# A change to a kernel

A Trainium2 kernel in raw Bass. Each change is traced through the code before it is run; then its result is given, and at the end why.

## The inputs

The reference program's inputs, by name, type and shape:

~~~text
L0_attn_x: float32 [4, 1024, 128]
L0_attn_W_in: float32 [128, 512]
L0_attn_conv_w: float32 [256, 4]
L0_attn_conv_b: float32 [256]
L0_attn_W_xproj: float32 [256, 40]
L0_attn_W_dt: float32 [8, 256]
L0_attn_b_dt: float32 [256]
L0_attn_A_log: float32 [256, 16]
L0_attn_D: float32 [256]
L0_attn_W_out: float32 [256, 128]
L0_ffn_wg: float32 [128, 8]
L0_ffn_w1: float32 [8, 128, 512]
L0_ffn_b1: float32 [8, 512]
L0_ffn_w2: float32 [8, 512, 128]
L0_ffn_b2: float32 [8, 128]
L1_attn_Wq: float32 [128, 128]
L1_attn_Wk: float32 [128, 128]
L1_attn_Wv: float32 [128, 128]
L1_attn_Wo: float32 [128, 128]
L1_attn_Wf1: float32 [128, 8]
L1_attn_Wf2: float32 [8, 128]
L1_attn_Wg1: float32 [128, 8]
L1_attn_Wg2: float32 [8, 128]
L1_attn_norm_weight: float32 [128]
L1_ffn_phi_w: float32 [2048, 128]
L1_ffn_phi_b: float32 [2048]
L1_ffn_expert_w: float32 [64, 128, 128]
L1_ffn_expert_b: float32 [64, 128]
~~~

## The kernel

This version passes the check below. Parts that the changes do not touch are left out, as marked.

~~~python
from contextlib import ExitStack
import numpy as np
import concourse.bass as bass
from concourse import mybir
F32 = mybir.dt.float32
BF16 = mybir.dt.bfloat16
U32 = mybir.dt.uint32
ALU = mybir.AluOpType
ACT = mybir.ActivationFunctionType
AX = mybir.AxisListType.X
P = 128
CHUNK = 512
EPS = 1e-5
LOWEST = -3.0e38
BATCH, TIME, D = 4, 1024, 128
TOKENS = BATCH * TIME
TILES = TOKENS // P
PER_BATCH = TIME // P
HALVES = TIME // CHUNK
CHUNKS = TOKENS // CHUNK
PER_CHUNK = CHUNK // P
E, K, H = 8, 2, 512
HB = H // P
CAP = K * (TOKENS // E)
SLOTS = E * CAP
ROW = D + 1
# ... lines 27 to 30 left out
CONV_PAD = DCONV - 1
HEADS, HD = 16, 8
NEXP, PSLOT = 64, 32
SOFT = NEXP * PSLOT
ST = SOFT // P
EPT = P // PSLOT
NH = NEXP // 2
UNITS = 2 * TILES
RING = 4
HW = SOFT // 2
GROUP = 4
PUT = 8
ENGINES = 5
KEPT = (0, 2, 3, 5)
GROUPS = BATCH * DT
# ... lines 46 to 52 stand in the diff
        sems = {}
        def sem(name):
            if name not in sems:
                sems[name] = ctx.enter_context(nc.semaphore(name))
            return sems[name]
        def ds(start, size):
            return bass.ds(start, size)
        def repeat(eng, n, body):
            body(0, True)
            with eng.Fori(1, n) as i:
                body(i, False)
        X = sb("X", [P, TILES, D])
        XN = sb("XN", [P, TILES, ROW])
        XT = sb("XT", [P, BATCH, CONV_PAD + TIME])
        ps = ctx.enter_context(nc.psum_tensor("ps", [P, 8, CHUNK], F32))
        loads = [[], []]
        def resident(name, shape, src, dt=F32):
            t = sb("c_" + name, shape, dt)
            full = t[tuple(slice(None) for _ in shape)]
            loads[name not in ("ident", "rev", "wg", "row_id")].append((full, src))
            return t
        ident = resident("ident", [P, P], a["k_ident"])
# ... lines 75 to 78 left out
        b2 = resident("b2", [P, E, D], a["L0_ffn_b2"].partition_broadcast(P))
# ... lines 80 to 87 left out
        W_out = resident("W_out", [P, DT, D], a["L0_attn_W_out"].rearrange("(k p) n -> p k n", p=P))
        phiT = sb("c_phiT", [P, SOFT])
        phi_bc = resident("phi_bc", [P, ST], a["h_phi_b"])
        same_p = resident("same_p", [P, P], a["k_same_p"])
        Wq = resident("Wq", [P, D], a["L1_attn_Wq"])
        Wk = resident("Wk", [P, D], a["L1_attn_Wk"])
        Wv = resident("Wv", [P, D], a["L1_attn_Wv"])
        Wo = resident("Wo", [P, D], a["L1_attn_Wo"])
        Wf1 = resident("Wf1", [P, HD], a["L1_attn_Wf1"])
        Wg1 = resident("Wg1", [P, HD], a["L1_attn_Wg1"])
        Wf2 = resident("Wf2", [HD, D], a["L1_attn_Wf2"])
        Wg2 = resident("Wg2", [HD, D], a["L1_attn_Wg2"])
# ... lines 100 to 108 left out
        zero = sb("zero", [P, ROW])
# ... lines 110 to 112 left out
        phi_b3 = sb("phi_b3", [3, SOFT], BF16)
# ... lines 114 to 116 left out
        stage = sb("stage", [P, HALVES, CHUNK])
        ARENA = 120 * 256
        arena = sb("arena", [P, ARENA])
        class Cut:
            def __init__(self):
                self.at = 0
            def __call__(self, shape, dt=F32):
                n = int(np.prod(shape))
                words = n if dt != BF16 else (n + 1) // 2
                words = (words + 7) // 8 * 8
                assert self.at + words <= ARENA, (self.at + words, ARENA)
                t = arena[:, self.at:self.at + words]
                self.at += words
                if dt != F32:
                    t = t.bitcast(dt)
                t = t[:, 0:n]
                if len(shape) == 2:
                    t = t.rearrange("p (a b) -> p a b", b=shape[1])
                if len(shape) == 3:
# ... lines 136 to 150 stand in the diff
        dtile = cut([EC, PER_CHUNK, ROW])
        dT = cut([EC, CHUNK])
        hT = cut([EC, HB, CHUNK])
        yo = cut([EC, PER_CHUNK, D])
        yg = cut([TILES, K, D])
        g8 = [cut([TILES, E]) for _ in range(3)]
        g1 = [cut([TILES]) for _ in range(10)]
        mask = cut([K, TILES * E], BF16)
        run = [cut([K * TILES * E]) for _ in range(3)]
        g64 = [cut([K * TILES]) for _ in range(8)]
        gate = cut([K, TILES])
        rank = cut([K, TILES])
        put_at = cut([K * TILES], U32)
        empty = cut([PER_CHUNK])
        y_at = cut([EC * PER_CHUNK], U32)
        assert cut.at <= setup_at, (cut.at, setup_at)
        cut = Cut()
# ... lines 168 to 172 left out
        pre = cut.at
# ... lines 174 to 176 left out
        cut.at = pre
# ... lines 178 to 181 left out
        cut.at = pre
# ... lines 183 to 189 left out
        cut = Cut()
# ... lines 191 to 203 left out
        cut = Cut()
        We = cut([NEXP, D])
        Yt = cut([ST, D])
# ... lines 207 to 209 left out
        combine_at = cut.at
        eb = cut([ST, D])
        slots_at = cut.at
        slotX = cut([SOFT])
        slotA = cut([SOFT])
        slotB = cut([SOFT])
        assert cut.at - combine_at == ST * CHUNK
        cut.at = combine_at
        Ec_odd = cut([ST, CHUNK])
        Ec = [cut([ST, CHUNK]), Ec_odd]
        cut.at = NEXP * D
# ... lines 221 to 223 left out
        assert cut.at <= combine_at
        cut.at = slots_at
# ... lines 226 to 232 left out
        flat = arena[:, 0:NEXP * D]
        t8 = flat[:, 0:4096].rearrange("p (a b) -> p a b", b=CHUNK)
        t4 = flat[:, 4096:6144].rearrange("p (a b) -> p a b", b=CHUNK)
        t2 = flat[:, 6144:7168].rearrange("p (a b) -> p a b", b=CHUNK)
        t1 = flat[:, 7168:7680]
        Rz = flat[:, 7680:8192]
        def pbank(i, n=1):
            return ps[:, i, :] if n == 1 else ps[:, i:i + n, :].rearrange("p a b -> p (a b)")
        def over(t, n):
            return t.unsqueeze(2).to_broadcast([t.shape[0], t.shape[1], n])
        def below(i, n):
            return isinstance(i, int) and i < n
        def dispatch_loop(eng, units):
            units(0)
            units(1)
            with eng.Fori(2, UNITS // RING - 1) as i:
                units(i)
# ... lines 250 to 256 stand in the diff
                eng.nop(nofuse=True)
        def tap(d, h, j):
            return u_pad[:, d, CHUNK * h + j:CHUNK * (h + 1) + j]
        class Chain:
            def __init__(self, eng, name):
                self.eng, self.sem, self.n = eng, sem(name), 0
            def __call__(self, ins):
                self.n += 1
                ins.then_inc(self.sem, 1)
                self.eng.wait_ge(self.sem, self.n)
        def unit(g):
            return g // (DT * DS), g // DS % DT, g % DS
        block = ctx.enter_context(nc.Block())
        @block.sync
        def _(sp_):
            for b in range(BATCH):
                sp_.dma_start(X[:, PER_BATCH * b:PER_BATCH * (b + 1), :],
# ... lines 274 to 289 stand in the diff
                    sp_.dma_start(w1s[:, b, :], a["L0_ffn_w1"][ds(e, 1), :, :].rearrange("a d h -> (a d) h"))\
                        .then_inc(sem(f"w_in{b}"), 16)
                    sp_.dma_start(w2s[:, b, :, :], a["L0_ffn_w2"][ds(e, 1), :, :].rearrange("a (k p) d -> p (a k) d", p=P))\
# ... lines 293 to 298 stand in the diff
                    for p in range(2):
                        for c in range(EC):
                            if not (first and p == 0):
                                sp_.wait_ge(sem("d_T"), 16 * m + 4 * i + 2 * p + c - 1)
                                sp_.wait_ge(sem("y_at"), 16 * m + 4 * i + 2 * p + c - 1)
                            sp_.dma_start(dtile[:, c, :, :], dsp[:, ds(4 * i + 2 * p + c, 1), :, :].rearrange("p a j d -> p (a j) d"))\
                                .then_inc(sem(f"d_in{c}"), 16)
                        if not (first and p == 0) and not (last and p == 1):
                            sp_.wait_ge(sem("l2"), 16 * m + 4 * i + 2 * p)
                            weights(2 * i + p + 1, 1 - p)
                pair(0, True)
                with sp_.Fori(1, E // 2 - 1) as i:
                    pair(i, False)
                pair(E // 2 - 1, False, True)
                for c in range(EC):
                    sp_.wait_ge(sem(f"y_put{c}"), 16 * PER_CHUNK * E * (m + 1))
                yv = ytok[m].rearrange("(t p q) d -> p t q d", p=P, q=K)
                for g in range(TILES // GROUP):
                    sp_.dma_start(yg[:, GROUP * g:GROUP * (g + 1), :, :], yv[:, GROUP * g:GROUP * (g + 1), :, :])\
# ... lines 318 to 324 stand in the diff
            sp_.wait_ge(sem("stored"), 16 * CHUNKS)
            sp_.wait_ge(sem("pre_all"), 1)
            for g in range(SCANS):
                b, d, n = unit(g)
                if g >= NB:
                    sp_.wait_ge(sem("dBu"), g + 1 - NB)
                sp_.dma_start(Bs[:, g % NB, :], bvals[n, TIME * b:TIME * (b + 1)].partition_broadcast(P)).then_inc(sem(f"row_in{g % NB}"), 16)
            sp_.wait_ge(sem("ysum"), SCANS)
            sp_.dma_start(phiT[:, :], a["h_phi_wT"]).then_inc(sem("consts1"), 16)
            stage_end(sp_, 2)
            experts(1, 2)
            def soft(k, last=False):
                sp_.dma_start(We, a["L1_ffn_expert_w"].rearrange("n d h -> d n h")).then_inc(sem("we"), 16)
                ebs = a["L1_ffn_expert_b"].rearrange("(s j) h -> j s h", j=EPT)
                for j in range(EPT):
                    sp_.dma_start(eb[PSLOT * j:PSLOT * (j + 1), :, :], ebs[j].partition_broadcast(PSLOT))\
                        .then_inc(sem("we"), 16)
                if not last:
                    stage_end(sp_, k + 1)
            soft(3)
            sp_.dma_start(head_sum, a["k_head_sum"]).then_inc(sem("head_sum"), 16)
            stage_end(sp_, 5)
            soft(5, True)
            for c in range(CHUNKS):
                sp_.wait_ge(sem("s_add"), CHUNKS + c + 1)
                sp_.dma_start(out.rearrange("b (j p) d -> p (b j) d", p=P)[:, 4 * c:4 * (c + 1), :], X[:, 4 * c:4 * (c + 1), :])\
                    .then_inc(sem("stored"), 16)
            sp_.wait_ge(sem("stored"), 2 * 16 * CHUNKS)
        @block.gpsimd
        def _(pool):
            pool.memset(onesb[:, :], 1.0).then_inc(sem("ones"), 1)
# ... lines 356 to 364 stand in the diff
                        if q and t % PUT == 0:
                            hold(pool, sem("second"), TILES // PUT * m + t // PUT + 1)
                        pool.indirect_dma_start(
                            disp[m], bass.IndirectOffsetOnAxis(ap=put_at[:, q * TILES + t:q * TILES + t + 1], axis=0),
                            XN[:, t, :], None, bounds_check=SLOTS - 1, oob_is_err=False)\
                            .then_inc(sem(f"put{t // PUT}"), 16)
                pool.wait_ge(sem("ytok_zero"), 16 * (m + 1))
                def store(i, first):
                    for c in range(EC):
                        hold(pool, sem("y_out"), 16 * m + EC * i + c + 1)
                        for j in range(PER_CHUNK):
                            pool.indirect_dma_start(
                                ytok[m], bass.IndirectOffsetOnAxis(ap=y_at[:, PER_CHUNK * c + j:PER_CHUNK * c + j + 1], axis=0),
                                yo[:, c, j, :], None, bounds_check=K * TOKENS - 1, oob_is_err=False)\
                                .then_inc(sem(f"y_put{c}"), 16)
                repeat(pool, E, store)
                pool.wait_ge(sem("gates"), m + 1)
                for g in range(TILES // GROUP):
                    hold(pool, sem(f"got{g}"), 16 * (m + 1))
                    group = slice(GROUP * g, GROUP * (g + 1))
                    pool.tensor_tensor(yg[:, group, :, :], yg[:, group, :, :],
                                       gate[:, :, group].rearrange("p q t -> p t q").unsqueeze(3).to_broadcast([P, GROUP, K, D]),
                                       ALU.mult).then_inc(sem("gated"), 1)
                    hold(pool, sem("gated"), 8 * m + g + 1)
                    pool.tensor_tensor(yg[:, group, 0, :], yg[:, group, 0, :], yg[:, group, 1, :], ALU.add)\
                        .then_inc(sem("y_sum"), 1)
                stage_end(pool, k + 1)
            experts(0, 0)
            def input_term(g):
# ... lines 394 to 398 left out
                pool.tensor_tensor(w[g % NW], dtu[:, g // DS % 2, :], Bs[:, g % NB, :], ALU.mult).then_inc(sem("dBu"), 1)
            def output_term(g):
                hold(pool, sem("scan"), g + 1)
                hold(pool, sem("Cs"), g // 2 + 1)
                pool.tensor_tensor(w[g % NW], w[g % NW], Cs[:, g // 2 % 2, :], ALU.mult).then_inc(sem("hC_odd"), 1)
# ... lines 404 to 412 left out
            stage_end(pool, 2)
            experts(1, 2)
            def soft(s, k):
                base = UNITS * s
                def normalise(u, r):
# ... lines 418 to 420 left out
                    pool.tensor_tensor(Dd[:, r, :].rearrange("p (n q) -> p n q", q=PSLOT),
                                       Ed[:, r, :].rearrange("p (n q) -> p n q", q=PSLOT),
                                       over(rD[:, r, :], PSLOT), ALU.mult).then_inc(sem("Dd"), 1)
                def shift(u, r):
# ... lines 425 to 427 left out
                    pool.tensor_tensor(Ed[:, r, :].rearrange("p (n q) -> p n q", q=PSLOT),
                                       Lc[:, r, :].rearrange("p (n q) -> p n q", q=PSLOT),
                                       over(mD[:, r, :], PSLOT), ALU.subtract).then_inc(sem("Es"), 1)
# ... lines 431 to 439 left out
                if s == 0:
                    stage_end(pool, k + 1)
            soft(0, 3)
            def gla(b, first):
                for v in range(HD):
                    hold(pool, sem("kv_scan"), HD * b + v + 1)
                    pool.tensor_tensor(kv[:, v % NKV, :], q_s[:, ds(b, 1), :].rearrange("p a t -> p (a t)"), kv[:, v % NKV, :],
                                       ALU.mult).then_inc(sem("qS"), 1)
            repeat(pool, BATCH, gla)
            stage_end(pool, 5)
            soft(1, 5)
        @block.scalar
        def _(act):
            chain = Chain(act, "act_chain")
# ... lines 454 to 456 left out
                act.activation(ln_s[:, 6, ds(4 * c, 4)], ln_s[:, 5, ds(4 * c, 4)], ACT.Ln).then_inc(sem("ln_ln"), 1)
                hold(act, sem("ln_ln"), 8 * n + c + 1)
                act.activation(ln_s[:, 7, ds(4 * c, 4)], ln_s[:, 6, ds(4 * c, 4)], ACT.Exp, scale=-0.5)\
                    .then_inc(sem("ln_rstd"), 1)
            def ln_copies(n, b, h, bank):
                c = 2 * b + h
                if n in KEPT:
                    hold(act, sem("ln_x"), 8 * n + c + 1)
                    act.activation(XN[:, ds(4 * c, 4), 0:D], stage[:, h, :].rearrange("p (j d) -> p j d", d=D),
                                   ACT.Copy).then_inc(sem("ln_keep"), 1)
                hold(act, sem("ln_T"), 8 * n + c + 1)
                act.activation(XT[:, ds(b, 1), CONV_PAD + CHUNK * h:CONV_PAD + CHUNK * (h + 1)].rearrange("p a t -> p (a t)"),
                               pbank(bank), ACT.Copy).then_inc(sem("ln_XT"), 1)
            for c in range(CHUNKS):
                ln_scale(0, c)
# ... lines 472 to 478 stand in the diff
                if m == 0:
                    act.wait_ge(sem("consts1"), 16 * len(loads[1]))
                    chain(act.activation(A_neg[:, :, :], A_log[:, :, :], ACT.Exp))
                    chain(act.activation(A_neg[:, :, :], A_neg[:, :, :], ACT.Copy, scale=-1.0))
                def evac_T(v, c):
                    hold(act, sem("d_T"), v + 1)
                    act.activation(dT[:, c, :], pbank(c), ACT.Copy).then_inc(sem("dT"), 1)
                base = 16 * m
                evac_T(base, 0)
                def chunks(i, first, last=False):
                    for p in range(2):
                        for c in range(EC):
                            v = base + 4 * i + 2 * p + c
                            for hb in (0, 2):
                                hold(act, sem("l1"), HB * v + hb + 1)
# ... lines 494 to 508 left out
                stage_end(act, k + 1)
# ... lines 510 to 591 left out
            stage_end(act, 2)
            experts(1, 2)
            def soft(s, k):
# ... lines 595 to 600 left out
                def copy_xn(t, r):
                    if not below(t, 2):
                        hold(act, sem("slotX"), base + 2 * t - 2)
                    act.activation(xns[:, r, :], XN[:, ds(t, 1), 0:D].rearrange("p a d -> p (a d)"),
# ... lines 605 to 638 left out
                for h in range(2):
                    hold(act, sem("slot_v"), 2 * s + h + 1)
                    chain(act.activation(slotB[:, 1024 * h:1024 * (h + 1)], pbank(4 + 2 * h, 2), ACT.Ln, bias=eps[:, :]))
# ... lines 642 to 649 left out
                def exp_T(v, c, first, before=None, beside=None, at=0):
                    for t in range(ST):
                        if beside and t == at:
                            beside()
                        if before and t == ST - 4:
                            ln_scale(4, 2 * before[0] + before[1])
                        hold(act, sem("LT"), ST * v + t + 1)
# ... lines 657 to 669 left out
                exp_T(base, 0, True, beside=slots_tanh, at=12)
                hold(act, sem("Yt"), 4 * (s + 1))
                exp_T(base + 1, 1, True, beside=lambda: finish(base), at=9)
# ... lines 673 to 689 left out
                if s == 0:
                    stage_end(act, k + 1)
# ... lines 692 to 727 left out
            stage_end(act, 5)
            soft(1, 5)
        @block.vector
        def _(dve):
            chain = Chain(dve, "dve_chain")
            dve.memset(zero[:, :], 0.0).then_inc(sem("zeroed"), 1)
            chain(dve.memset(XT[:, :, 0:CONV_PAD], 0.0))
            def ln_statistics(n, c):
# ... lines 736 to 742 left out
                two_mean, gap, m2, gap2, var0, var, _, _, mean = (ln_s[:, j, ds(4 * c, 4)] for j in range(9))
                dve.tensor_tensor(two_mean, even(1), odd(1), ALU.add)
                dve.tensor_tensor(gap, even(1), odd(1), ALU.subtract)
                dve.tensor_tensor(m2, even(2), odd(2), ALU.add).then_inc(sem("ln_step"), 1)
                dve.wait_ge(sem("ln_step"), 3 * v + 2)
                dve.scalar_tensor_tensor(gap2, gap, 0.25, gap, ALU.mult, ALU.mult)
                dve.tensor_scalar(mean, two_mean, 0.5, None, ALU.mult)
                dve.tensor_scalar(var0, m2, 1.0 / D, EPS, ALU.mult, ALU.add).then_inc(sem("ln_step"), 1)
                dve.wait_ge(sem("ln_step"), 3 * v + 3)
                dve.tensor_tensor(var, var0, gap2, ALU.add).then_inc(sem("ln_var"), 1)
            def ln_apply(n, c, h):
                v = 8 * n + c
                dve.wait_ge(sem("ln_rstd"), v + 1)
                if not (isinstance(v, int) and v < 2):
                    dve.wait_ge(sem("ln_T"), v - 1)
                    if n in KEPT and not (isinstance(c, int) and c < 2):
                        dve.wait_ge(sem("ln_keep"), 8 * KEPT.index(n) + c - 1)
                for j in range(PER_CHUNK):
                    t = 4 * c + j
                    ins = dve.tensor_scalar(stage[:, h, D * j:D * (j + 1)], X[:, ds(t, 1), :].rearrange("p a d -> p (a d)"),
                                            ln_s[:, 8, ds(t, 1)], ln_s[:, 7, ds(t, 1)], ALU.subtract, ALU.mult)
                ins.then_inc(sem("ln_x"), 1)
            for c in range(CHUNKS):
                if c % 2 == 0:
                    dve.wait_ge(sem(f"row_in{c // 2}"), 16)
                ln_statistics(0, c)
                if c:
                    ln_apply(0, c - 1, (c - 1) % 2)
            ln_apply(0, CHUNKS - 1, 1)
            dve.wait_ge(sem("consts0"), 16 * len(loads[0]))
            chain(dve.tensor_copy(tri[:, :], tri_f))
            def derive():
                dve.wait_ge(sem("consts1"), 16 * len(loads[1]))
                for d in range(DT):
                    dve.tensor_scalar(diag_D[:, d, :], ident[:, :], D_skip[:, d:d + 1], None, ALU.mult)
                dve.tensor_copy(W_bc3[:, :, 96:96 + RANK], W_x[:, :, 0:RANK])
                for j in range(3):
                    dve.tensor_copy(W_bc3[:, :, 32 * j:32 * (j + 1)], W_x[:, :, RANK:RANK + 32])
                for dst, src in ((identb, ident[:, :]), (row32, row32_f)):
# ... lines 782 to 799 stand in the diff
                revb = rev[:, :].unsqueeze(1).to_broadcast([P, TILES, E])
                m1, m2, d21, e2, den, gt1, gt2 = g1[0], g1[1], g1[4], g1[5], g1[6], g1[7], g1[8]
                incl, loc, tmp = run
                place, ok, lc, base, slot, far = (g.rearrange("p (a b) -> p a b", b=TILES) for g in g64[0:6])
                wide = TILES * E
                chain(dve.tensor_copy(XN[:, :, D], row_id[:, :]))
                for q, top in enumerate((m1, m2)):
                    src = lg if q == 0 else g8[2]
                    mq = mask[:, q, :].rearrange("p (t e) -> p t e", e=E)
                    chain(dve.tensor_reduce(top, src, AX, ALU.max))
                    chain(dve.tensor_tensor(g8[0], src, over(top, E), ALU.is_equal))
                    chain(dve.tensor_tensor(g8[1], g8[0], revb, ALU.mult))
                    chain(dve.tensor_reduce(rank[:, q, :], g8[1], AX, ALU.max))
                    chain(dve.tensor_tensor(mq, g8[1], over(rank[:, q, :], E), ALU.is_equal))
                    dve.nop().then_inc(sem("masks"), 1)
                    if q == 0:
                        chain(dve.scalar_tensor_tensor(g8[2], mq, LOWEST, lg, ALU.mult, ALU.add))
                    else:
                        dve.tensor_tensor(d21, m2, m1, ALU.subtract).then_inc(sem("g_diff"), 1)
                    dve.wait_ge(sem("counts"), 2 * m + q + 1)
                    at = slice(wide * q, wide * (q + 1))
# ... lines 821 to 823 left out
                    for e in range(E):
                        ins = dve.tensor_tensor_scan(iv[:, :, e], ones64[:, 0:before], tv[:, :, e], 0.0, ALU.mult, ALU.add)
                    chain(ins)
                    chain(dve.tensor_tensor(tmp[:, at], incl[:, at], pbank(6)[:, at], ALU.subtract))
                    chain(dve.tensor_tensor(loc[:, at], tmp[:, at], pbank(5)[:, at], ALU.add))
                    chain(dve.tensor_tensor(tmp[:, at], loc[:, at], mask[:, q, :], ALU.mult))
                    chain(dve.tensor_reduce(place[:, q, :], tmp[:, at].rearrange("p (t e) -> p t e", e=E), AX, ALU.add))
                    dve.tensor_scalar(ok[:, q, :], place[:, q, :], CAP + 0.5, None, ALU.is_lt)
                    dve.tensor_scalar(lc[:, q, :], place[:, q, :], float(CAP), -1.0, ALU.min, ALU.add)
                    chain(dve.tensor_scalar(base[:, q, :], rank[:, q, :], -float(CAP), float(SLOTS), ALU.mult, ALU.add))
                    dve.tensor_tensor(slot[:, q, :], base[:, q, :], lc[:, q, :], ALU.add)
                    chain(dve.tensor_scalar(far[:, q, :], ok[:, q, :], -FAR, FAR, ALU.mult, ALU.add))
                    dve.tensor_tensor(put_at[:, TILES * q:TILES * (q + 1)], far[:, q, :], slot[:, q, :], ALU.add)\
                        .then_inc(sem("slots"), 1)
                dve.wait_ge(sem("g_exp"), m + 1)
                chain(dve.tensor_scalar(den, e2, 1.0, None, ALU.add))
                chain(dve.reciprocal(gt1, den))
                chain(dve.tensor_tensor(gt2, e2, gt1, ALU.mult))
                for q, g in enumerate((gt1, gt2)):
                    chain(dve.scalar_tensor_tensor(gate[:, q, :], g, 0.5, ok[:, q, :], ALU.mult, ALU.mult))
                dve.nop().then_inc(sem("gates"), 1)
                if m == 0:
                    derive()
                for g in range(TILES // PUT):
                    dve.wait_ge(sem(f"put{g}"), 16 * PUT * (K * m + 1))
                    ids = XN[:, PUT * g:PUT * (g + 1), D]
                    dve.tensor_scalar(ids, ids, 1.0, None, ALU.add).then_inc(sem("second"), 1)
                sbase = 16 * m
                def places(v, c, loaded, used):
                    rows = dtile[:, c, :, D]
# ... lines 854 to 858 left out
                    dve.tensor_scalar(empty, rows, 0.5, FAR, ALU.is_lt, ALU.mult).then_inc(sem("empty"), 1)
                    dve.wait_ge(sem("empty"), v + 1)
                    dve.scalar_tensor_tensor(y_at[:, PER_CHUNK * c:PER_CHUNK * (c + 1)], rows, -1.0, empty, ALU.add, ALU.add)\
                        .then_inc(sem("y_at"), 1)
                def chunks(i, first):
                    for p in range(2):
                        for c in range(EC):
                            r = 4 * i + 2 * p + c
                            v = sbase + r
                            for hb in (1, 3):
                                dve.wait_ge(sem("l1"), HB * v + hb + 1)
                                dve.tensor_scalar(hT[:, c, hb, :], pbank(2 + hb),
                                                  b1[:, ds(2 * i + p, 1), hb:hb + 1].rearrange("p a b -> p (a b)"), 0.0,
                                                  ALU.add, ALU.max).then_inc(sem("hT_dve"), 1)
# ... lines 873 to 876 left out
                def add_bias(v, c, e, stored):
# ... lines 878 to 880 left out
                    dve.tensor_tensor(yo[:, c, :, :], pbank(6 + c).rearrange("p (j d) -> p j d", d=D),
                                      b2[:, ds(e, 1), :].to_broadcast([P, PER_CHUNK, D]), ALU.add).then_inc(sem("y_out"), 1)
                repeat(dve, E // 2, chunks)
                add_bias(sbase + 15, 1, E - 1, 8 * m + 7)
                for grp in range(TILES // GROUP):
                    dve.wait_ge(sem("y_sum"), 8 * m + grp + 1)
                    xb = X[:, GROUP * grp:GROUP * (grp + 1), :]
                    chain(dve.tensor_tensor(xb, xb, yg[:, GROUP * grp:GROUP * (grp + 1), 0, :], ALU.add))
# ... lines 889 to 892 left out
                stage_end(dve, k + 1)
            experts(0, 0)
            chain(dve.memset(u_pad[:, :, 0:CONV_PAD], 0.0))
            dve.nop().then_inc(sem("u_padded"), 1)
            def split_bc(v, b, h):
# ... lines 898 to 901 left out
                dve.tensor_tensor(bcf[0:96, :], pbank(6 + h)[0:96, :], S[0:96, :], ALU.subtract).then_inc(sem("bc_rest"), 1)
# ... lines 903 to 906 left out
                dve.tensor_tensor(S[64:96, :], bcf[64:96, :], bcm[64:96, :], ALU.subtract).then_inc(sem("BCs"), 1)
            def project(b, first):
                for h in range(HALVES):
                    v = 2 * b + h
                    for j in range(1, DCONV):
                        for d in range(DT):
                            dve.wait_ge(sem(f"tap{d}"), 3 * v + j)
                            dve.scalar_tensor_tensor(cacc[:, d, :], tap(d, h, j), conv_w[:, d, j:j + 1], cacc[:, d, :],
                                                     ALU.mult, ALU.add).then_inc(sem(f"conv{d}" if j == DCONV - 1 else f"tap{d}"), 1)
# ... lines 916 to 919 left out
            def deltas(b, first):
                for h in range(HALVES):
                    v = 2 * b + h
                    for d in range(DT):
                        dve.wait_ge(sem("sp1"), DT * v + d + 1)
                        dve.tensor_scalar(sp_relu[:, h, d, :], pbank(DT * h + d), b_dt[:, d:d + 1], 0.0, ALU.add, ALU.max)\
# ... lines 926 to 928 left out
                    for d in range(DT):
                        dve.tensor_tensor(dlt[d][:, ds(b * TIME + CHUNK * h, CHUNK)], sp_relu[:, h, d, :], sp_ln[:, h, d, :],
                                          ALU.add).then_inc(sem("delta"), 1)
# ... lines 932 to 937 left out
            dve.nop().then_inc(sem("pre_all"), 1)
            def steps_times_u(q):
# ... lines 940 to 942 left out
                dve.tensor_tensor(dtu[:, q % 2, :], dlt[d][:, TIME * b:TIME * (b + 1)], uc[:, d, b, :], ALU.mult)\
                    .then_inc(sem("dtu"), 1)
            def scan(g):
                dve.wait_ge(sem("dA"), g + 1)
                dve.wait_ge(sem("dBu"), g + 1)
                dve.tensor_tensor_scan(w[g % NW], pbank(2 + 2 * (g % 2), 2), w[g % NW], 0.0, ALU.mult, ALU.add)\
                    .then_inc(sem("scan"), 1)
            def output_term(g):
                dve.wait_ge(sem("scan"), g + 1)
                dve.wait_ge(sem("bc"), g + 2)
                dve.tensor_tensor(w[g % NW], w[g % NW], pbank(0, 2), ALU.mult).then_inc(sem("hC_even"), 1)
            def gated(q):
                b, d = q // DT, q % DT
                dve.wait_ge(sem("ysum"), DS * (q + 1))
                dve.tensor_tensor(uc[:, d, b, :], pbank(6, 2), zs[:, d, b, :], ALU.mult).then_inc(sem("yz"), 1)
# ... lines 958 to 970 left out
            for c in range(CHUNKS):
                dve.wait_ge(sem("m_out"), c + 1)
                xb = X[:, 4 * c:4 * (c + 1), :]
                chain(dve.tensor_tensor(xb, xb, pbank(c % 4).rearrange("p (j d) -> p j d", d=D), ALU.add))
                dve.nop().then_inc(sem("m_add"), 1)
# ... lines 976 to 979 left out
            stage_end(dve, 2)
            experts(1, 2)
            def soft(s, k):
# ... lines 983 to 991 left out
                def sums(u, r):
                    dve.wait_ge(sem("Ed"), u + 1)
                    dve.tensor_reduce(sD[:, r, :], Ed[:, r, :].rearrange("p (n q) -> p n q", q=PSLOT), AX, ALU.add)\
# ... lines 995 to 1010 left out
                chain(dve.tensor_tensor(mxC[:, 0, :, :], mxC[:, 0, :, :], mxC[:, 1, :, :], ALU.max))
                chain(dve.tensor_scalar(mCs[:, :, 0:PSLOT], mxC[:, 0, :, :], -1.0, None, ALU.mult))
                dve.scalar_tensor_tensor(mCs[:, :, PSLOT:2 * PSLOT], mxC[:, 0, :, :], -1.0, mCs[:, :, 0:PSLOT],
                                         ALU.mult, ALU.subtract).then_inc(sem("mCs"), 1)
                for h in range(2):
                    dve.wait_ge(sem("slot_m"), 2 * s + h + 1)
                    dve.tensor_tensor(slotA[:, 1024 * h:1024 * (h + 1)], slotX[:, 1024 * h:1024 * (h + 1)], pbank(2 * h, 2),
                                      ALU.subtract).then_inc(sem("slot_c"), 1)
                for h in range(2):
                    dve.wait_ge(sem("slot_r"), 2 * s + h + 1)
                    dve.tensor_tensor(slotA[:, 1024 * h:1024 * (h + 1)], slotA[:, 1024 * h:1024 * (h + 1)],
                                      slotB[:, 1024 * h:1024 * (h + 1)], ALU.mult).then_inc(sem("slot_n"), 1)
                for g in range(4):
# ... lines 1024 to 1026 left out
                    dve.tensor_tensor(Yt[:, 4 * g:4 * (g + 1), :], pbank(4 + g).rearrange("p (s h) -> p s h", h=D),
                                      eb[:, 4 * g:4 * (g + 1), :], ALU.add).then_inc(sem("Yt"), 1)
                base = CHUNKS * s
                def normalise(v, c):
                    ec = Ec[c]
                    for j, (dst, lo, hi) in enumerate(((t8[:, 0:4, :], ec[:, 0:4, :], ec[:, 4:8, :]),
# ... lines 1033 to 1035 left out
                        if j < 2:
                            dve.wait_ge(sem("Ec"), ST * v + 8 * (j + 1))
                        else:
                            dve.wait_ge(sem("tree"), 5 * v + j)
                        dve.tensor_tensor(dst, lo, hi, ALU.add).then_inc(sem("tree"), 1)
                    dve.wait_ge(sem("Rz"), v + 1)
                    for g in range(2):
                        half = ec[:, 8 * g:8 * (g + 1), :]
                        dve.tensor_tensor(half, half, Rz.unsqueeze(1).to_broadcast([P, ST // 2, CHUNK]), ALU.mult)\
                            .then_inc(sem("C"), 1)
                def residual(v, i2, c):
                    dve.wait_ge(sem("y_tok"), v + 1)
                    xb = X[:, ds(8 * i2 + 4 * c, 4), :]
                    dve.scalar_tensor_tensor(xb, pbank(6).rearrange("p (j d) -> p j d", d=D), 0.5, xb, ALU.mult, ALU.add)\
# ... lines 1050 to 1070 left out
                if s == 0:
                    stage_end(dve, k + 1)
            soft(0, 3)
            for v in range(HD):
                ins = dve.tensor_copy(Wvv[:, v, :].rearrange("p (h k) -> p h k", k=HD),
                                      Wv[:, :].rearrange("p (h v) -> p h v", v=HD)[:, :, v:v + 1].to_broadcast([P, HEADS, HD]))
            ins.then_inc(sem("Wvv"), 1)
            def gla_in(b, first):
                for h in range(HALVES):
                    v = 2 * b + h
                    for j, (t, c) in enumerate(((q_s, float(HD) ** -0.5), (k_s, 1.0))):
                        dve.wait_ge(sem("qk_sig"), 2 * v + j + 1)
                        dve.scalar_tensor_tensor(t[:, ds(b, 1), CHUNK * h:CHUNK * (h + 1)].rearrange("p a t -> p (a t)"),
                                                 pbank(j), c, sg[:, j, :], ALU.mult, ALU.mult).then_inc(sem("qk"), 1)
# ... lines 1085 to 1088 left out
            def gated(b):
                dve.wait_ge(sem("osum"), HD * (b + 1))
                dve.tensor_tensor(og[:, ds(b, 1), :].rearrange("p a t -> p (a t)"), g_s[:, ds(b, 1), :].rearrange("p a t -> p (a t)"),
                                  pbank(4, 2), ALU.mult).then_inc(sem("og"), 1)
            def heads(v):
# ... lines 1094 to 1096 left out
                dve.scalar_tensor_tensor(nrm[:, v % 2, :], og[:, v // 2, CHUNK * (v % 2):CHUNK * (v % 2 + 1)],
                                         norm_w[:, 0:1], rms[:, 1, :], ALU.mult, ALU.mult).then_inc(sem("nrm"), 1)
            def attended(v):
                dve.wait_ge(sem("a_out"), v + 1)
                xb = X[:, 4 * v:4 * (v + 1), :]
                dve.tensor_tensor(xb, xb, pbank(7).rearrange("p (j d) -> p j d", d=D), ALU.add).then_inc(sem("a_add"), 1)
# ... lines 1103 to 1119 left out
            for b in range(BATCH):
                kb, fb = k_s[:, b, :], f_s[:, b, :]
                for v in range(HD):
# ... lines 1123 to 1126 left out
                    dve.tensor_tensor(kv[:, v % NKV, :], kb, pbank(2 * (v % 2), 2), ALU.mult).then_inc(sem("kv"), 1)
                    dve.wait_ge(sem("kv"), n + 1)
                    dve.tensor_tensor_scan(kv[:, v % NKV, :], fb, kv[:, v % NKV, :], 0.0, ALU.mult, ALU.add)\
# ... lines 1130 to 1134 left out
            stage_end(dve, 5)
            soft(1, 5)
        @block.tensor
        def _(pe):
            pe.wait_ge(sem("ones"), 4)
            pe.wait_ge(sem("consts0"), 16 * len(loads[0]))
            def ln_turn(n, c, h, bank):
                v = 8 * n + c
                pe.wait_ge(sem("ln_x"), v + 1)
                if not (isinstance(v, int) and v == 0):
                    pe.wait_ge(sem("ln_XT"), v)
                for j in range(PER_CHUNK):
                    ins = pe.transpose(pbank(bank)[:, P * j:P * (j + 1)], stage[:, h, P * j:P * (j + 1)], ident[:, :])
                ins.then_inc(sem("ln_T"), 1)
            def gates(n, c):
                pe.wait_ge(sem("ln_XT"), 8 * n + c + 1)
                for t in range(PER_CHUNK * c, PER_CHUNK * (c + 1)):
                    b, j = t // PER_BATCH, t % PER_BATCH
                    ins = pe.matmul(pbank(7)[:, E * t:E * (t + 1)], XT[:, b, CONV_PAD + P * j:CONV_PAD + P * (j + 1)], wg[:, :],
                                    start=True, stop=True)
                if c == CHUNKS - 1:
                    ins.then_inc(sem("logits"), 1)
            for c in range(CHUNKS):
                ln_turn(0, c, c % 2, 0)
# ... lines 1159 to 1165 stand in the diff
                for q in range(K):
                    at = slice(TILES * E * q, TILES * E * (q + 1))
                    pe.wait_ge(sem("masks"), K * m + q + 1)
                    pe.matmul(pbank(5)[:, at], tri[:, :], mask[:, q, :], start=True, stop=True)
                    pe.matmul(pbank(6)[:, at], onesb[:, :], mask[:, q, :], start=True, stop=True).then_inc(sem("counts"), 1)
                base = 16 * m
                def turn(v, c, loaded):
                    pe.wait_ge(sem(f"d_in{c}"), 16 * loaded)
                    if not (isinstance(v, int) and v < 2):
                        pe.wait_ge(sem("dT"), v - 1)
                    for j in range(PER_CHUNK):
                        ins = pe.transpose(pbank(c)[:, P * j:P * (j + 1)], dtile[:, c, j, 0:D], ident[:, :])
                    ins.then_inc(sem("d_T"), 1)
                def layer1(v, c, p):
                    pe.wait_ge(sem("dT"), v + 1)
# ... lines 1181 to 1215 left out
                stage_end(pe, k + 1)
# ... lines 1217 to 1256 left out
            def spread(g):
# ... lines 1258 to 1263 left out
                for h in range(HALVES):
                    ins = pe.matmul(pbank(h), row32[:, DS + n:DS + n + 1].to_broadcast([96, P]),
# ... lines 1266 to 1273 left out
            def add(g):
                pe.wait_ge(sem("hC_odd" if g % 2 else "hC_even"), g // 2 + 1)
                for h in range(HALVES):
                    ins = pe.matmul(pbank(6 + h), ident[:, :], w[g % NW][:, CHUNK * h:CHUNK * (h + 1)],
                                    start=False, stop=(g % DS == DS - 1))
                ins.then_inc(sem("ysum"), 1)
            for g in range(0, SCANS, 2):
                spread(g + 1)
                if g:
                    if g % DS == 2:
                        skip(g // DS)
                    add(g - 2)
                spread(g)
                if g:
                    add(g - 1)
            add(SCANS - 2)
            add(SCANS - 1)
            pe.wait_ge(sem("yz"), GROUPS)
            for c in range(CHUNKS):
                if c >= 4:
                    pe.wait_ge(sem("m_add"), c - 3)
                for j in range(PER_CHUNK):
                    t = PER_CHUNK * c + j
                    at = P * (t % PER_BATCH)
                    for d in range(DT):
                        ins = pe.matmul(pbank(c % 4)[:, P * j:P * (j + 1)], uc[:, d, t // PER_BATCH, at:at + P], W_out[:, d, :],
                                        start=(d == 0), stop=(d == DT - 1))
                ins.then_inc(sem("m_out"), 1)
                if c > 1:
                    ln_turn(2, c - 2, c % 2, 6)
                if c > 2:
                    gates(2, c - 3)
            for c in range(CHUNKS - 3, CHUNKS):
                if c > CHUNKS - 3:
                    ln_turn(2, c, c % 2, 6)
                gates(2, c)
            stage_end(pe, 2)
            experts(1, 2)
# ... lines 1312 to 1317 stand in the diff
                        pe.wait_ge(sem("xts"), TILES * s + t + 1)
                    if not below(u, 2):
                        pe.wait_ge(sem("Lc"), u - 1)
                    for c in range(2):
                        at = HW * h + CHUNK * c
                        pe.matmul(pbank(2 * h + c), xts[:, r // 2, :], phiT[:, at:at + CHUNK], start=True, stop=False)
                        ins = pe.matmul(pbank(2 * h + c), onesb[0:3, :], phi_b3[:, at:at + CHUNK], start=False, stop=True)
                    ins.then_inc(sem("L"), 1)
                def gather(u, t, r, start, stop):
                    h = r % 2
                    pe.wait_ge(sem("Dd"), u + 1)
                    if h == 0:
                        pe.wait_ge(sem("xns"), TILES * s + t + 1)
                    for c in range(2):
                        ins = pe.matmul(pbank(4 + 2 * h + c), xns[:, r // 2, :], Dd[:, r, CHUNK * c:CHUNK * (c + 1)],
# ... lines 1333 to 1344 left out
                for h in range(2):
                    pe.wait_ge(sem("clipped"), 2 * s + h + 1)
                    for c in range(2):
                        at = 1024 * h + CHUNK * c
                        ins = pe.matmul(pbank(2 * h + c), mean_w[:, :], slotX[:, at:at + CHUNK], start=True, stop=True)
# ... lines 1350 to 1355 left out
                for h in range(2):
                    pe.wait_ge(sem("mCT"), 4 * s + 2 * (h + 1))
                    pe.wait_ge(sem("slot_sq"), 2 * s + h + 1)
                    for c in range(2):
                        at = 1024 * h + CHUNK * c
                        ins = pe.matmul(pbank(4 + 2 * h + c), mean_w[:, :], slotB[:, at:at + CHUNK], start=True, stop=True)
                    ins.then_inc(sem("slot_v"), 1)
                base = CHUNKS * s
                def logits_T(v, b, c, early, beside=None):
                    for t in range(ST):
                        if beside and t == 9:
                            beside()
                        if not (early and t < 4):
                            pe.wait_ge(sem("Ec"), ST * v + t - 3)
# ... lines 1370 to 1387 left out
                def combine(v, c, early):
                    if not early:
                        pe.wait_ge(sem("yT"), v)
                    for t in range(ST):
                        if t % 8 == 0:
                            pe.wait_ge(sem("C"), 2 * v + t // 8 + 1)
                        ins = pe.matmul(pbank(5), Yt[:, t, :], Ec[c][:, t, :], start=(t == 0), stop=(t == ST - 1))
                    ins.then_inc(sem("yT_ps"), 1)
                def turn_y(v, early):
# ... lines 1397 to 1399 left out
                    for j in range(PER_CHUNK):
                        ins = pe.transpose(pbank(6)[:, P * j:P * (j + 1)], yT[:, P * j:P * (j + 1)], ident[:, :])
# ... lines 1402 to 1424 left out
                if s == 0:
                    stage_end(pe, k + 1)
# ... lines 1427 to 1499 left out
            stage_end(pe, 5)
# ... lines 1501 to 1518 left out
def kernel(**inputs):
# ... lines 1520 to 1523 left out
    arrays = {k: arr[k] for k in (
        "L0_attn_x", "L0_attn_W_in", "L0_attn_conv_w", "L0_attn_W_xproj", "L0_attn_W_dt", "L0_attn_A_log", "L0_attn_W_out", "L0_ffn_wg",
        "L0_ffn_w1", "L0_ffn_w2", "L0_ffn_b2", "L1_attn_Wq", "L1_attn_Wk", "L1_attn_Wv", "L1_attn_Wo", "L1_attn_Wf1",
        "L1_attn_Wf2", "L1_attn_Wg1", "L1_attn_Wg2", "L1_ffn_phi_b", "L1_ffn_expert_w", "L1_ffn_expert_b")}
    arrays["h_b1"] = np.ascontiguousarray(arr["L0_ffn_b1"].reshape(E, HB, P).transpose(2, 0, 1))
    arrays["h_conv_b"] = col(arr["L0_attn_conv_b"])
    arrays["h_b_dt"] = col(arr["L0_attn_b_dt"])
    arrays["h_D"] = col(arr["L0_attn_D"])
    arrays["h_phi_wT"] = np.ascontiguousarray(arr["L1_ffn_phi_w"].T)
    arrays["h_phi_b"] = col(arr["L1_ffn_phi_b"])
    arrays["h_norm_w"] = col(arr["L1_attn_norm_weight"])
    arrays.update(constants())
    nc = bacc.Bacc("TRN2", target_bir_lowering=False, num_devices=1)
    a, named = {}, {}
    for name, v in arrays.items():
        named["in_" + name] = v
        a[name] = nc.dram_tensor("in_" + name, v.shape, mybir.dt.from_np(v.dtype), kind="ExternalInput").ap()
    out = nc.dram_tensor("out_x", (BATCH, TIME, D), F32, kind="ExternalOutput").ap()
# ... lines 1542 to 1547 stand in the diff
~~~

## The check

Each version is built for the chip and then run in the instruction-level simulator with its race detector on. The run must end, and the outputs must be finite and agree with the reference within bounds. A version can fail by a data race, a semaphore race, a deadlock, NaN or inf, wrong values, a read of memory that it has not written, or a refusal by the build. The simulator fills memory that was never written with NaN and refuses most reads of bytes that still belong to an earlier tile. The race detector takes semaphore waits and drains, with what follows from them, as order. Queue order serves between TensorE's matmuls and transposes, except in the row-tile case below; on another engine it does not order a compute instruction's write after an earlier compute instruction's read, whatever the distance. It also counts as data races, when nothing orders them, two engines on one PSUM bank and 32-partition quadrant, reads included; two matmuls from different row tiles of one tiling mode into one bank and quadrant; and two Pool instructions in which different Q7 cores both read or both write the same 16 partitions, the cores being counted from each operand's start partition. A wait on an engine's compute instruction covers its earlier compute instructions. Most reads of SBUF or PSUM bytes last written under another tensor's name are refused, padding included.

## Change 1, to the kernel above

~~~diff
--- before.py
+++ after.py
@@ -46,7 +46,7 @@
 SCANS = GROUPS * DS
 NW = 6
 NB = 4
-def build(nc, a, out, disp, ytok, bvals):
+def build(nc, a, out, disp, ytok, bvals, prows):
     with ExitStack() as ctx:
         def sb(name, shape, dt=F32):
             return ctx.enter_context(nc.sbuf_tensor(name, shape, dt))
@@ -136,15 +136,15 @@
                     t = t.rearrange("p (a b c) -> p a b c", b=shape[1], c=shape[2])
                 return t
         cut = Cut()
-        cut.at = ARENA - 9 * SOFT // 2 - 2 * D
+        cut.at = ARENA - 6 * P
         setup_at = cut.at
-        phi_b3f, row, rest, acc = (cut([SOFT])[0:3, :] for _ in range(4))
-        part = cut([SOFT], BF16)[0:3, :]
+        phi_f, phi_rest = (cut([P])[0:ST, :] for _ in range(2))
+        phi_part = [cut([P], BF16)[0:ST, :] for _ in range(3)]
         tri_f = cut([P])
         row32_f = cut([32])[0:96, :]
         loads[0].append((tri_f, a["k_tri"]))
         loads[1].append((row32_f, a["k_row32"]))
-        loads[1].append((phi_b3f, a["L1_ffn_phi_b"].partition_broadcast(3)))
+        loads[1].append((phi_f, a["L1_ffn_phi_b"].rearrange("(t p) -> t p", p=P)))
         cut = Cut()
         w1s = cut([2, H])
         w2s = cut([2, HB, D])
@@ -250,7 +250,7 @@
             units(UNITS // RING - 1)
         def stage_end(eng, k):
             eng.drain().then_inc(sem("stage"), 1)
-            eng.wait_ge(sem("stage"), ENGINES * (k + 1))
+            eng.wait_ge(sem("stage"), ENGINES * k)
         def hold(eng, s, value):
             eng.wait_ge(s, value)
             if not isinstance(value, int):
@@ -274,16 +274,14 @@
                               a["L0_attn_x"][b].rearrange("(j p) d -> p j d", p=P)).then_inc(sem(f"row_in{b}"), 16)
             for dst, src in loads[0]:
                 sp_.dma_start(dst, src).then_inc(sem("consts0"), 16)
-            def clear(m):
-                for t, name in ((disp[m], "disp_zero"), (ytok[m], "ytok_zero")):
-                    width = t.shape[1]
-                    sp_.dma_start(t.rearrange("(p a) d -> p a d", p=P),
-                                  zero[:, 0:width].unsqueeze(1).to_broadcast([P, SLOTS // P, width])).then_inc(sem(name), 16)
+            def clear(t, name):
+                width = t.shape[1]
+                sp_.dma_start(t.rearrange("(p a) d -> p a d", p=P),
+                              zero[:, 0:width].unsqueeze(1).to_broadcast([P, SLOTS // P, width])).then_inc(sem(name), 16)
             sp_.wait_ge(sem("zeroed"), 1)
-            clear(0)
+            clear(disp[0], "disp_zero")
             for dst, src in loads[1]:
                 sp_.dma_start(dst, src).then_inc(sem("consts1"), 16)
-            stage_end(sp_, 0)
             def experts(m, k):
                 dsp = disp[m].rearrange("(e c j p) d -> p (e c) j d", c=EC, j=PER_CHUNK, p=P)
                 def weights(e, b):
@@ -293,6 +291,13 @@
                         .then_inc(sem(f"w_in{b}"), 16)
                 weights(0, 0)
                 weights(1, 1)
+                if m == 0:
+                    clear(ytok[0], "ytok_zero")
+                    sp_.wait_ge(sem("phi_part"), 1)
+                    for j in range(3):
+                        sp_.dma_start(prows[j].rearrange("(t p) -> t p", p=P), phi_part[j]).then_inc(sem("phi_b3"), 16)
+                    sp_.wait_ge(sem("phi_b3"), 16 * 3)
+                    sp_.dma_start(phi_b3[0:3, :], prows).then_inc(sem("phi_b3"), 16)
                 for g in range(TILES // PUT):
                     sp_.wait_ge(sem(f"put{g}"), 16 * K * PUT * (m + 1))
                 def pair(i, first, last=False):
@@ -318,7 +323,8 @@
                         .then_inc(sem(f"got{g}"), 16)
                 stage_end(sp_, k + 1)
             experts(0, 0)
-            clear(1)
+            clear(disp[1], "disp_zero")
+            clear(ytok[1], "ytok_zero")
             for v in range(CHUNKS):
                 sp_.wait_ge(sem("dts"), 3 * (v + 1))
                 sp_.dma_start(bvals[:, CHUNK * v:CHUNK * (v + 1)], Bf[:, CHUNK * v:CHUNK * (v + 1)]).then_inc(sem("stored"), 16)
@@ -356,9 +362,9 @@
             pool.memset(mean_w[:, :], 1.0 / P).then_inc(sem("ones"), 1)
             pool.memset(ones64[:, :], 1.0).then_inc(sem("ones"), 1)
             pool.memset(eps[:, :], EPS).then_inc(sem("ones"), 1)
-            stage_end(pool, 0)
             def experts(m, k):
                 pool.wait_ge(sem("disp_zero"), 16 * (m + 1))
+                pool.wait_ge(sem("ln_keep"), CHUNKS * (2 * m + 1))
                 for q in range(K):
                     hold(pool, sem("slots"), K * m + q + 1)
                     for t in range(TILES):
@@ -472,7 +478,6 @@
                 if c:
                     ln_copies(0, (c - 1) // 2, (c - 1) % 2, 0)
             ln_copies(0, BATCH - 1, 1, 0)
-            stage_end(act, 0)
             def experts(m, k):
                 hold(act, sem("g_diff"), m + 1)
                 act.activation(g1[5], g1[4], ACT.Exp).then_inc(sem("g_exp"), 1)
@@ -782,18 +787,13 @@
                     chain(dve.tensor_copy(dst[:, :], src))
                 for j in range(EPT):
                     chain(dve.tensor_copy(row128[:, 32 * j:32 * (j + 1)], row32[0:64, :]))
-                chain(dve.tensor_copy(rest, phi_b3f))
                 for j in range(3):
-                    chain(dve.tensor_copy(part, rest))
-                    if j == 0:
-                        chain(dve.tensor_scalar(acc, part, ident[0:3, 0:1], None, ALU.mult))
-                    else:
-                        chain(dve.scalar_tensor_tensor(acc, part, ident[0:3, j:j + 1], acc, ALU.mult, ALU.add))
+                    src = phi_rest if j else phi_f
+                    chain(dve.tensor_copy(phi_part[j], src))
                     if j < 2:
-                        chain(dve.tensor_tensor(row, rest, part, ALU.subtract))
-                        chain(dve.tensor_copy(rest, row))
-                chain(dve.tensor_copy(phi_b3[:, :], acc))
-            stage_end(dve, 0)
+                        chain(dve.tensor_tensor(phi_rest, src, phi_part[j], ALU.subtract))
+                dve.nop().then_inc(sem("phi_part"), 1)
+            dve.wait_ge(sem("ones"), 4)
             def experts(m, k):
                 dve.wait_ge(sem("logits"), m + 1)
                 lg = pbank(7)[:, 0:TILES * E].rearrange("p (t e) -> p t e", e=E)
@@ -1159,7 +1159,6 @@
                 if c:
                     gates(0, c - 1)
             gates(0, CHUNKS - 1)
-            stage_end(pe, 0)
             def xt(b, h, shift=0):
                 return XT[:, ds(b, 1), CONV_PAD + CHUNK * h - shift:CONV_PAD + CHUNK * (h + 1) - shift].rearrange("p a t -> p (a t)")
             def experts(m, k):
@@ -1312,6 +1311,7 @@
             def soft(s, k):
                 base = UNITS * s
                 pe.wait_ge(sem("consts1"), 16 * (len(loads[1]) + 1))
+                pe.wait_ge(sem("phi_b3"), 16 * 4)
                 def logits(u, t, r):
                     h = r % 2
                     if h == 0:
@@ -1542,6 +1542,7 @@
     disp = [nc.dram_tensor(f"slot_inputs{m}", (SLOTS, ROW), F32, kind="Internal").ap() for m in range(2)]
     ytok = [nc.dram_tensor(f"token_outputs{m}", (K * TOKENS, D), F32, kind="Internal").ap() for m in range(2)]
     bvals = nc.dram_tensor("input_gates", (DS, TOKENS), F32, kind="Internal").ap()
-    build(nc, a, out, disp, ytok, bvals)
+    prows = nc.dram_tensor("bias_rows", (3, SOFT), BF16, kind="Internal").ap()
+    build(nc, a, out, disp, ytok, bvals, prows)
     r = run_bass_kernel_spmd(nc, [named], core_ids=[0])
     return r.results[0]["out_x"]
~~~

### Trace

1. Diff in order.
   - `build` gains `prows`, a DRAM tensor (3, SOFT) in BF16.
   - The setup area at the arena's end shrinks to 6*P words. It holds `phi_f`, `phi_rest`, three `phi_part`, `tri_f` and `row32_f`. The phi bias is loaded as [16, 128].
   - `stage_end` waits for `ENGINES * k`.
   - SP: `clear` takes a tensor and a name. Only `disp[0]` is cleared early, and stage 0 is removed. `experts(0)` clears `ytok[0]`, waits for `phi_part`, sends three rows to `prows`, waits 48 on `phi_b3`, and loads `phi_b3`. `disp[1]` and `ytok[1]` are cleared later.
   - Pool: stage 0 is removed and a wait on `ln_keep` for `CHUNKS * (2 * m + 1)` is added.
   - ACT and PE: stage 0 is removed.
   - DVE: the split in `derive` is rewritten with an increment of `phi_part`. Stage 0 is replaced by a wait on `ones` for 4.
   - PE `soft` waits on `phi_b3` for 64. `kernel` allocates `prows`.

2. Setup space. `ARENA - 6 * P` = 30720 - 768 = 29952. The cuts take 128 + 128 + 3*64 + 128 + 32 = 608 words, within 768. The `cut.at <= setup_at` assert now has a higher limit (the old one was 30720 - 9216 - 256 = 21248), so it still holds if it held before. `SOFT` = 2048 and `ST` = 16, so the bias as "(t p) -> t p" is [16, 128], matching `[0:ST, :]`.

3. Stage numbering. The remaining calls are 1 (end of `experts(0,0)`), 2, 3, 4 (end of the first `soft`) and 5. Each of the five engines increments once per stage. Stage 1 now needs 5 and stage 5 needs 25, which are exactly the counts available. Every engine lost its stage-0 call: SP, Pool, ACT, DVE and PE. The numbering is consistent.

4. The new split. j=0: `phi_part[0]` is the bf16 of `phi_f`, and `phi_rest` = `phi_f` - part 0. j=1: part 1 comes from `phi_rest`, then `phi_rest` is reduced in place at equal addresses. j=2: part 2. Each instruction is in `chain`, which waits for its completion, so the later `dve.nop()` increment follows finished writes. `phi_f` is loaded under `consts1`, which `derive` awaits in full. These are VectorE operations on SBUF starting at partition 0, which is legal.

5. The DRAM round trip. Could SP read `prows` before it lands? The Trainium skill on DMA engines says a dependent DMA needs the earlier one's full completion count, since neither queue nor engine orders them. Three DMAs give 48, and `sp_.wait_ge(sem("phi_b3"), 16 * 3)` needs all of them. The fourth is issued only afterwards and brings the count to 64, which PE awaits. bf16 goes to bf16, so there is no cast on the SP queue. Closed.

6. Does SP's wait on `phi_part` form a cycle? DVE reaches `derive` after `logits`, `counts`, `g_exp` and `consts1`. The first three come from PE and ACT without SP's later work, and the `consts1` loads were issued before `experts`. Both first weights are issued earlier too. `put{g}` is awaited by DVE only after `derive`. No cycle at m=0.

7. Orders the removed barrier gave.
   - `onesb`: PE waits `ones` 4 at its start. `ones64` on DVE: the new wait of 4.
   - `tri` precedes `masks` in DVE's chain.
   - `rev` and `row_id`: DVE waited on `consts0`.
   - ACT's use of `A_log` and later constants follows its `consts1` wait.
   - Bank 0: PE's `gates(0, 7)` waits `ln_XT` 8, so ACT's last evacuation is done before `turn` writes bank 0.
   - Bank 7: `logits` comes with the last gates matmul, before DVE reads it.
   - `disp[0]` zeroing: Pool waits `disp_zero` 16. `ytok[0]`: Pool waits `ytok_zero` 16 before `store`.
   - `zero`: SP waits `zeroed` before any clear.

8. `XN[:, t, :]` is scattered by Pool, and ACT writes `XN[..., 0:D]` in `ln_copies`. The barrier used to cover this at m=0, and the new wait takes its place. How many `ln_keep` increments exist? `ln_copies(n, ...)` increments only `if n in KEPT`, KEPT = (0, 2, 3, 5), once per chunk, CHUNKS = 4096/512 = 8. At m=0 the wait is 8*(1) = 8, exactly the eight copies of norm 0. Satisfied.

9. At m=1 the wait is 8*(2+1) = 24. Norm 0 gives 8. Norm 1 is not in KEPT. Norm 2 is built before `experts(1, 2)`: PE runs `ln_turn(2, ...)` and `gates(2, ...)` before `stage_end(pe, 2)`. That makes 16. DVE's own count agrees: `8 * KEPT.index(n) + c - 1` takes norm 2 as increments 9 to 16 and norm 3 as 17 to 24.

10. Could norm 3 be computed before Pool passes? Norm 3 follows the residual add at the end of `experts(1)`: DVE waits `y_sum` at 8*m + grp + 1 = 9 upward, then adds `yg` into X. The call lines for norm 3 are left out. Placement is bounded by the printed ones: norm 2 is consumed by the gates of `experts(1)`, `soft(0)` consumes the kept XN of norm 3, and norm 4 is scaled within `soft`. Norm 3 would also overwrite XN, which `experts(1)` still has to scatter.

11. Following the cycle: Pool is stopped at 24 with the value at 16 and issues no puts for m=1. DVE stops at `put{g}` >= 16*8*3 = 384, with 256 present. SP stops at `put{g}` >= 16*2*8*2 = 512. PE gets no `d_in`, so no `d_T` for ACT. `y_sum` for m=1 comes only from Pool, past its own wait. No engine can raise `ln_keep`.

12. Remaining: `disp_zero` and `ytok_zero` reach 32 by the two later clears, and neither blocks Pool first.

13. Weighing: the m=0 path and the bias round trip look sound. The Pool wait in the second expert layer asks for 24 where only 16 can come first, on every schedule. The forecast is a hang in `experts(1, 2)`.

Verdict before the run: it deadlocks (chance of passing: 4 in 100).

### Result

The version deadlocked.

~~~text
DeadlockException: Deadlock detected!
simulate(): machine quiescent with 23 timeline(s) still parked — deadlock:
  core 0 I-10668: parked on SemWait { wait: SyncWait { sync_type: semaphore, id: 117, ant_name: Some("d_in0"), wait_mode: sem_ge_imm, wait_value: Some(144), wait_reg: None }, receive_overhead_ns: 12 }
  core 0 I-1642: parked on SemWait { wait: SyncWait { sync_type: semaphore, id: 142, ant_name: Some("ln_keep"), wait_mode: sem_ge_imm, wait_value: Some(24), wait_reg: None }, receive_overhead_ns: 8 }
  core 0 I-3411: parked on SemWait { wait: SyncWait { sync_type: semaphore, id: 119, ant_name: Some("d_T"), wait_mode: sem_ge_imm, wait_value: Some(17), wait_reg: None }, receive_overhead_ns: 8 }
[cut]
~~~

## Trying a fix

Step 9 found it; the cut message confirms it: I-1642 wants `ln_keep` at 24, Pool's m=1 wait. I-10668 (`d_in0` at 144) and the `d_T` 17 wait are downstream. Change 1 counted a skipped norm; the repair must count kept norms, giving 8 and 16.

~~~diff
--- before.py
+++ after.py
@@ -365,5 +365,5 @@
             def experts(m, k):
                 pool.wait_ge(sem("disp_zero"), 16 * (m + 1))
-                pool.wait_ge(sem("ln_keep"), CHUNKS * (2 * m + 1))
+                pool.wait_ge(sem("ln_keep"), CHUNKS * (m + 1))
                 for q in range(K):
                     hold(pool, sem("slots"), K * m + q + 1)
~~~

Norm 0 gives `ln_keep` 8 and norm 2 gives 16, so both waits of Pool can pass, and each still covers every copy into `XN` that its scatters read. Nothing else changes and no space is added. The remaining risk is a race that the hang hid in the second expert layer or in `soft`, where `phi_b3` from `prows` is first used; its count of 64 and its split look right, so a pass is likely. Chance of passing: 90 in 100.

The patched version passed the check.

The run confirms that the waits at 8 and 16 can both be met and that the removed stage 0 and the `prows` round trip pass the check; the patched version was not run on a chip. The patch cures the fault: Pool still waits for every kept copy that its scatters read. It gives up no part of the change, and the printed lines show no other wait that counts a skipped norm.

## Why change 1 failed

The rule that decides the case comes from the code: a wait must not need an increment that lies behind it. Before the change, Pool had no wait on `ln_keep`; stage 0 ordered ACT's copies before the first layer's scatters, and `stage_end` 2 those of the second. The Trainium skill's page on debugging hangs lists unsatisfiable semaphore waits as a cause of hangs, so a chip would hang too (not run).

The trace in hindsight. The forecast was right. Steps 8, 9 and 11 decided it, and recounted they hold. Step 10 placed norm 3 partly by inference, because its call lines are left out; the deadlock bears out that its increments do not come first. The failing run reached Pool's m = 1 wait, so the m = 0 wait of 8 and SP's wait on `phi_part` do not block. The pass of the patched version settles, for the checker, the removed stage 0 and the bias round trip through `prows`, which it keeps.

To carry over. When a barrier is replaced by a wait on a shared cumulative semaphore, count the increments that really come before each use, leaving out the iterations that a condition such as `if n in KEPT` skips, and check that none of those needed lies behind the wait.
